# A change to a kernel

A Trainium2 kernel in raw Bass. Each change is traced through the code before it is run; then its result is given, and at the end why.

## The inputs

The reference program's inputs, by name, type and shape:

~~~text
x: float32 [64, 3, 96, 96]
cls_tok: float32 [1, 1, 192]
L0_tok_W: float32 [192, 768]
L0_tok_b: float32 [192]
L0_attn_W_Q: float32 [12, 192, 64]
L0_attn_b_Q: float32 [12, 64]
L0_attn_W_K: float32 [12, 192, 64]
L0_attn_b_K: float32 [12, 64]
L0_attn_W_V: float32 [12, 192, 64]
L0_attn_b_V: float32 [12, 64]
L0_attn_W_O: float32 [12, 64, 192]
L0_attn_b_O: float32 [192]
L0_ffn_gate_w: float32 [192, 8]
L0_ffn_gate_b: float32 [8]
L0_ffn_w1: float32 [8, 192, 768]
L0_ffn_b1: float32 [8, 768]
L0_ffn_w2: float32 [8, 768, 192]
L0_ffn_b2: float32 [8, 192]
~~~

## The kernel

This version passes the check below. Parts that the changes do not touch are left out, as marked.

~~~python
import concourse.bass as bass
from concourse import mybir
from contextlib import ExitStack
import math
def vit_tower_kernel(nc, xt, row_bias, bo_rows, tok_wt, w_qkv, b_qkv, w_o, gate_w, gate_b,
                     w1, b1, w2, b2, ident_in, out, NI, T, H):
    fp32, bf16 = mybir.dt.float32, mybir.dt.bfloat16
    fp32r = mybir.dt.float32r
    i32, u32 = mybir.dt.int32, mybir.dt.uint32
    ALU = mybir.AluOpType
    ACT = mybir.ActivationFunctionType
    AX = mybir.AxisListType
    P = 128
    NIT, P, KF, W2T = xt.shape
    D = row_bias.shape[1]
    HD = w_qkv.shape[1] // 3
    DH = HD // H
    E, F = b1.shape
    D1 = D - P
    G3 = 3
    TT = G3 * T
    NT = -(-NI // G3)
    NTOK = NI * T
    NPAD = NT * TT
    LAST = NTOK - (NT - 1) * TT
    HC = H // 2
    HB = 4
    NG = H // HB
    KH = F // P
    ROW = D + 2
    REGION = NTOK + P
    NTILE = (2 * NTOK - E) // P + E
    U = 4
# ... lines 34 to 41 left out
    with ctx:
        def sb(name, shape, dt=fp32):
            return ctx.enter_context(nc.sbuf_tensor(name, shape, dt))
        def sem(name):
            return ctx.enter_context(nc.semaphore(name))
        bank = [ctx.enter_context(nc.psum_tensor(f"bank{i}", [P, 512], fp32)) for i in range(8)]
        ident = sb("ident", [P, P])
        MK = T + G3
        member = sb("member", [P, TT], bf16)
        mask = sb("mask", [P, HB * TT], bf16)
        tri = sb("tri", [TT, TT], bf16)
        onesb = sb("onesb", [TT, P], bf16)
        mhalf = sb("mhalf", [TT, 1])
# ... lines 55 to 73 stand in the diff
        NX, KH0 = 4, 2
        XE = KF * W2T
        xin = [wb[:, n * XE:(n + 1) * XE].rearrange("p (k t) -> p k t", k=KF) for n in range(NX)]
        at = NX * XE
        wtok = wb[:, at:at + KF * D].rearrange("p (k d) -> p k d", k=KF)
        at += KF * D
# ... lines 80 to 87 stand in the diff
        memberf = wb[0:D1, at:at + TT]
        at += TT
        trif = wb[0:TT, at:at + TT]
        at += TT
        iotai = wb[:, at:at + E].bitcast(i32)
        at += E
        idtabi = wb[:, at:at + NT].bitcast(i32)
        at += NT
        assert at <= 2 * EF
        w1b = w1bs[:, 0:EF].rearrange("p (e f) -> p e f", e=E)
        w1bl = w1bs[:, :].bitcast(fp32r)[0:D1 + 2, 0:EF]
        w1bh = w1bs[:, :].bitcast(fp32r)[:, EF:2 * EF]
# ... lines 100 to 111 stand in the diff
        xq = [sb(f"xq{u}", [P, ROW]) for u in range(U)]
        rowtab, exptab = sb("rowtab", [1, NTILE], i32), sb("exptab", [1, NTILE], i32)
        padtab = sb("padtab", [1, E], i32)
        with ExitStack() as cb:
            def sbb(name, shape, dt=fp32):
                return cb.enter_context(nc.sbuf_tensor(name, shape, dt))
# ... lines 118 to 123 left out
            with nc.sbuf_tensor("qk", [P, HC, 2, W2T], fp32) as qk:
# ... lines 125 to 135 left out
            with nc.sbuf_tensor("zeros", [TT, D], fp32) as zeros:
                pass
            pr = [sbb(f"pr{j}", [TT, H, TT]) for j in range(2)]
            mx = [sbb(f"mx{j}", [TT, H]) for j in range(2)]
            rinv = [sbb(f"rinv{j}", [TT, H]) for j in range(2)]
            with (nc.sbuf_tensor("pt0", [TT, HB, TT], fp32) as pt0, nc.sbuf_tensor("pt1", [TT, HB, TT], fp32) as pt1,
                  nc.sbuf_tensor("pt2", [TT, HB, TT], fp32) as pt2):
# ... lines 143 to 152 left out
            with nc.sbuf_tensor("xn0", [TT, D], fp32) as xn0, nc.sbuf_tensor("xn1", [TT, D], fp32) as xn1:
# ... lines 154 to 176 left out
            tii, tif = sbb("tii", [1, NTILE], i32), sbb("tif", [1, NTILE])
            NEARLY, EARLYP = 12, 6
            assert 2 * TT * 2 * EARLYP - (P - 1) * E > (NEARLY - 1) * P and NEARLY % U == 0
            cmp, cmpt = sbb("cmp", [1, NEARLY, E]), sbb("cmpt", [1, NEARLY, E])
# ... lines 181 to 186 stand in the diff
            ebase = sbb("ebase", [TT, 2, 1])
            et, before = sbb("et", [1, NTILE]), sbb("before", [1, NTILE])
            used = sbb("used", [1, NTILE])
            rowf = sbb("rowf", [1, NTILE])
            tables, ld_w2, zeros_done, sub0_done = semb("tables"), semb("ld_w2"), semb("zeros_done"), semb("sub0_done")
            xq_in = [semb(f"xq_in{u}") for u in range(U)]
            ld_tokw, ld_bo, ld_rowb, ld_ident, ld_small = semb("ld_tokw"), semb("ld_bo"), semb("ld_rowb"), semb("ld_ident"), semb("ld_small")
            ld_wtop, ld_wlow, ld_wo = semb("ld_wtop"), semb("ld_wlow"), semb("ld_wo")
# ... lines 195 to 200 left out
            whi_done, wlo_done = semb("whi_done"), semb("wlo_done")
# ... lines 202 to 205 left out
            xt_out, xt_low, res_done, row1_done = semb("xt_out"), semb("xt_low"), semb("res_done"), semb("row1_done")
            qk_full, qk_out, v_full, v_out = semb("qk_full"), semb("qk_out"), semb("v_full"), semb("v_out")
            masked, even_done, scored, sub_done, exp_done, p_done = (semb("masked"), semb("even_done"), semb("scored"), semb("sub_done"),
# ... lines 209 to 222 left out
            sent = [semb(f"sent{u}") for u in range(U)]
            settled, added = semb("settled"), semb("added")
            NLOOP = NTILE // U
            YB = 4
            def y_bank(t):
                return 0 if isinstance(t, int) and t < YB else 7
            LASTP = NIT - 1
# ... lines 230 to 240 stand in the diff
                return 2 * n + g if g < 2 else 2 * HB + n
            block = cb.enter_context(nc.Block())
            @block.sync
            def _(sp):
                def load_x(n):
                    sp.dma_start(xin[n % NX], xt[n, :, :, :]).then_inc(x_in[n % NX], 16)
                def store_h2(t):
                    sp.wait_ge(h2_done, t + 1)
                    rows = real_rows(t)
                    sp.dma_start(acc[t * TT:t * TT + rows, :], h2[t % 2][0:rows, :]).then_inc(acc_w[t % 2], 16)
# ... lines 251 to 255 left out
                sp.dma_start(bcol[:, :], b_qkv[:, :]).then_inc(ld_bcol, 16)
                load_x(2)
                sp.dma_start(wtop, w_qkv[0:P, :]).then_inc(ld_wtop, 16)
                load_x(3)
                for n in range(NX, NIT):
                    sp.wait_ge(emb_done, 2 * (n - NX) + 2)
# ... lines 262 to 268 stand in the diff
                sp.dma_start(gw0[:, :], gate_w[0:P, :]).then_inc(ld_small, 16)
                sp.dma_start(gw1[0:D1, :], gate_w[P:D, :]).then_inc(ld_small, 16)
                sp.dma_start(gw1[D1:D1 + 1, :], gate_b.rearrange("(a e) -> a e", a=1)).then_inc(ld_small, 16)
# ... lines 272 to 276 left out
                sp.wait_ge(b1_ready, 1)
                for m in range(2):
# ... lines 279 to 292 stand in the diff
                sp.dma_start(w1b[D1:D1 + 2, :, :].rearrange("a e f -> a (e f)"), b1_split[:, :]).then_inc(b1_in, 16)
                def load_rows(t, u):
                    row = sp.value_load(rowtab[0:1, t:t + 1] if isinstance(t, int) else rowtab[0:1, bass.ds(t, 1)],
                                        min_val=0, max_val=E * REGION)
                    sp.dma_start(xq[u][:, :], queue[bass.ds(row, P), :]).then_inc(xq_in[u], 16)
# ... lines 298 to 300 left out
                def pad_rows(e0, e1):
                    for e in range(e0, e1):
                        row = sp.value_load(padtab[0:1, e:e + 1], min_val=e * REGION, max_val=e * REGION + NTOK)
                        sp.dma_start(queue[bass.ds(row, P), :], padrow[:, :]).then_inc(pad_w, 16)
                sp.wait_ge(tables, 1)
# ... lines 306 to 337 left out
            def _(pool):
# ... lines 339 to 398 left out
                pool.sem_inc(added, U)
                rstd_b(0)
                def add_rows(u, scaled):
                    pool.wait_ge(y_scaled, scaled)
                    pool.sem_inc(settled, 1)
                    nc.gpsimd.indirect_dma_start(
                        out=acc[:, :], out_offset=bass.IndirectOffsetOnAxis(idx[u][:, :], 0),
                        in_=yout[u][:, :], in_offset=None, bounds_check=NTOK + P - 1, oob_is_err=True,
                        compute_op=ALU.add).then_inc(sent[u], 16)
                def rows_added(i, u):
                    pool.wait_ge(sent[u], i * 16 + 16)
                    pool.sem_inc(added, 1)
# ... lines 411 to 416 left out
                send_rows(LASTP - 1, 0, 1)
# ... lines 418 to 420 left out
                rstd_b(NT - 1)
                for c in range(1, 4):
# ... lines 423 to 465 stand in the diff
                        nc.scalar.copy(vs[t % 2][:, b * H // 2:(b + 1) * H // 2, :],
                                       bank[b][0:TT, 0:HD // 2].rearrange("p (h e) -> p h e", e=DH)).then_inc(v_out, 1)
                def exp(t):
                    act.wait_ge(sub_done, t + 1)
                    nc.scalar.activation(pr[t % 2][:, :, :], pr[t % 2][:, :, :], ACT.Exp, scale=DH ** -0.5).then_inc(exp_done, 1)
                def pt_evac(t, g):
                    b = 5 + g % 2
                    act.wait_ge(pt_full, t * NG + g + 1)
                    nc.scalar.copy(pt[g][:, :, :].rearrange("p h k -> p (h k)"), bank[b][0:TT, 0:HB * TT]).then_inc(pt_out, 1)
                def zt_evac(t, part):
                    b, c0, n = ((6, 0, 4), (5, 4, 2))[part]
                    act.wait_ge(pv_full, 2 * t + part + 1)
                    nc.scalar.copy(zt[t % 2][:, c0:c0 + n, :].rearrange("p c t -> p (c t)"), bank[b][:, 0:n * TT]).then_inc(zt_out, 1)
                def x2_evac(i):
# ... lines 480 to 482 left out
                    nc.scalar.copy(x2t1[0:D1, :, :], both[0:D1, :, 1, :]).then_inc(x2_out, 1)
                def row_copies(i):
# ... lines 485 to 488 left out
                    nc.scalar.copy(xr[p][:, :, :, D + 1], ids).then_inc(row_done, 1)
                def high_b(e):
                    act.wait_ge(ld_w1b, 32)
                    nc.scalar.copy(w1bh[:, e * F:(e + 1) * F], w1b[:, e, :]).then_inc(hib_done, 1)
                def high_a(e, tiles, residuals=0):
                    act.wait_ge(ld_w1a, 16)
                    act.wait_ge(v_full, 2 * tiles)
                    if residuals:
                        act.wait_ge(h2_done, residuals)
                    nc.scalar.copy(w1ah[:, e * F:(e + 1) * F], w1a[:, e, :]).then_inc(hia_done, 1)
                def gelu(t):
                    act.wait_ge(h_full, t + 1)
                    for n in range(2):
                        last = nc.scalar.activation(hid[:, n * F // 2:(n + 1) * F // 2], bank[1 + n][:, 0:F // 2], ACT.Gelu)
                    last.then_inc(gelu_done, 1)
                def hidden_out(t):
                    act.wait_ge(ht_full, t * 2 + 2)
                    nc.scalar.copy(hidt[:, 4:KH, :], bank[4][:, 0:(KH - 4) * P]).then_inc(ht_act, 1)
                def scale(t, u):
                    act.wait_ge(y_added, t + 2)
                    act.wait_ge(added, t + 1)
                    nc.scalar.activation(yout[u][:, :], ysum[u % 2][:, :], ACT.Copy,
                                         scale=xq[u][:, D:D + 1]).then_inc(y_scaled, 1)
                act.dma_start(wtok[:, 0:KH0, :], tok_wt[:, 0:KH0, :]).then_inc(head_w, 16)
                act.dma_start(wtok[:, KH0:KF, :], tok_wt[:, KH0:KF, :]).then_inc(ld_tokw, 16)
# ... lines 514 to 530 stand in the diff
                    t0, t1 = 2 * i, 2 * i + 1
                    if i >= 1:
                        qk_evac(i + 1, 0)
                    pt_evac(t0, 0)
                    pt_evac(t0, 1)
                    if i >= 1:
# ... lines 537 to 550 stand in the diff
                        row_copies(i - 1)
                    if 1 <= i <= 4:
# ... lines 553 to 558 stand in the diff
                    pt_evac(t1, 2)
# ... lines 560 to 577 stand in the diff
                exp(NT - 1)
                zt_evac(NT - 2, 0)
                zt_evac(NT - 2, 1)
                gelu(0)
                x2_evac(LASTP - 1)
# ... lines 583 to 612 left out
            def _(dve):
                links = [0]
                def link(ins):
                    links[0] += 1
                    ins.then_inc(dve_link, 1)
                    dve.wait_ge(dve_link, links[0])
                def embed_out(t):
                    j = t % 2
                    dve.wait_ge(emb_done, t + 1)
                    nc.vector.tensor_tensor(res[t], bank[emb_bank(t)][0:TT, 0:D], rowb, ALU.add).then_inc(h_done, 1)
# ... lines 623 to 625 left out
                def embed_norm(t):
# ... lines 627 to 631 left out
                    nc.vector.tensor_scalar(xn[j][:, :], res[t], mva[j][:, 0:1], rsa[j][:, 0:1],
                                            ALU.subtract, ALU.mult).then_inc(xn_done, 1)
                def tokens_low(t):
                    i, j = divmod(t, 2)
# ... lines 636 to 655 stand in the diff
                    j = t % 2
                    dve.wait_ge(scored, t + 1)
                    for g in range(NG):
                        sv = bank[2 + g][0:TT, 0:HB * TT].rearrange("q (h k) -> q h k", h=HB)
                        last = nc.vector.reduce_max(mx[j][:, g * HB:(g + 1) * HB], sv, AX.X)
                    link(last)
                    for g in range(NG):
                        sv = bank[2 + g][0:TT, 0:HB * TT].rearrange("q (h k) -> q h k", h=HB)
                        mb = mx[j][:, g * HB:(g + 1) * HB].rearrange("q (h o) -> q h o", o=1).to_broadcast([TT, HB, TT])
                        last = nc.vector.tensor_tensor(pr[j][:, g * HB:(g + 1) * HB, :], sv, mb, ALU.subtract)
                    last.then_inc(sub_done, 1)
# ... lines 667 to 709 left out
                def route(i):
# ... lines 711 to 713 left out
                    for j in range(2):
                        last = nc.vector.max(mx8[:, j, :], lg[:, j, :])
                    link(last)
                    nc.vector.tensor_tensor(dl[:, :, :], mx8[:, :, 1:2], mx8[:, :, 0:1], ALU.subtract).then_inc(dl_done, 1)
                    for j in range(2):
                        last = nc.vector.max_index(ix8[:, j, :], mx8[:, j, :], lg[:, j, :])
# ... lines 720 to 726 left out
                    nc.vector.tensor_tensor(mskb[:, :, :], msk[:, :, 0, :], msk[:, :, 1, :], ALU.add).then_inc(mask_done, 1)
                def slots(i):
# ... lines 729 to 732 left out
                    nc.vector.tensor_tensor(slot0[:, :], bank[7][:, 2 * E:3 * E], slot0[:, :], ALU.add).then_inc(rank_out, 1)
                    for n in range(2):
                        last = nc.vector.tensor_tensor(sel[:, :, n, :], msk[:, :, n, :], s8[:, :, :], ALU.mult)
# ... lines 736 to 739 left out
                    link(nc.vector.tensor_scalar(den[:, :, :], el[:, :, :], 1.0, None, ALU.add))
                    link(nc.vector.reciprocal(xr[p][:, :, 0, D:D + 1], den[:, :, :]))
                    nc.vector.tensor_tensor(xr[p][:, :, 1, D:D + 1], el[:, :, :], xr[p][:, :, 0, D:D + 1],
                                            ALU.mult).then_inc(slot_done, 1)
                def low_b(e):
# ... lines 745 to 751 stand in the diff
                    nc.vector.tensor_tensor(w1al[:, e * F:(e + 1) * F], w1a[:, e, :],
                                            w1ah[:, e * F:(e + 1) * F].bitcast(fp32), ALU.subtract)
# ... lines 754 to 756 left out
                def tiles_of(offset, dst):
                    link(nc.vector.tensor_tensor(cntf[:, :], offset[:, :], slot0[0:1, :], ALU.add))
# ... lines 759 to 778 left out
                def early_tables():
# ... lines 780 to 784 left out
                    nc.vector.tensor_copy(exptab[:, n], et[:, n]).then_inc(tables, 1)
# ... lines 786 to 795 left out
                def late_places():
                    place(NLATE, cmp2[:, :, :], cmpt2[:, :, :], weight)
                def late_tables():
                    n, late = slice(0, NLATE), slice(NEARLY, NTILE)
                    nc.vector.tensor_scalar(used[:, n], et[:, n], float(E), float(P), ALU.is_lt, ALU.mult)
                    link(nc.vector.scalar_tensor_tensor(rowf[:, n], tif[:, n], done[:, 0:1], before[:, n], ALU.add, ALU.subtract))
# ... lines 802 to 807 stand in the diff
                    v = u % 2
                    dve.wait_ge(xt_full, t + 1)
                    nc.vector.tensor_copy(xh0[v][:, :], bank[0][:, 0:P])
                    nc.vector.tensor_copy(xh1[v][0:D1, :], bank[0][0:D1, P:2 * P]).then_inc(link_c, 1)
                    nc.vector.tensor_copy(xhl[v][0:D1, :], bank[0][0:D1, P:2 * P]).then_inc(link_c, 1)
                    dve.wait_ge(link_c, t * 2 + 2)
                    nc.vector.tensor_tensor(xl0[v][:, :], bank[0][:, 0:P], xh0[v][:, :].bitcast(fp32), ALU.subtract)
                    nc.vector.tensor_tensor(xhl[v][D1:P, :], bank[0][0:D1, P:2 * P], xh1[v][0:D1, :].bitcast(fp32),
                                            ALU.subtract).then_inc(xt_ready, 1)
# ... lines 817 to 819 left out
                def add_bias(t, i, u):
                    e = dve.value_load(exptab[0:1, t:t + 1] if isinstance(t, int) else exptab[0:1, bass.ds(t, 1)],
                                       min_val=0, max_val=E - 1)
                    dve.wait_ge(xq_in[u], i * 16 + 16)
                    dve.wait_ge(added, t + 1)
# ... lines 825 to 827 left out
                    nc.vector.tensor_tensor(ysum[u % 2][:, :], bank[y_bank(t)][:, 0:D],
                                            b2s[:, :, :].rearrange("p e d -> p (e d)")[:, bass.ds(e * D, D)],
                                            ALU.add).then_inc(y_added, 1)
                nc.vector.memset(zeros[:, :], 0.0).then_inc(zeros_done, 1)
                nc.vector.memset(x2t1[D1:D1 + 1, :, :], 1.0).then_inc(row1_done, 1)
# ... lines 833 to 843 left out
                nc.vector.tensor_copy(tif[:, :], tii[:, :]).then_inc(const_dve, 1)
                dve.wait_ge(ld_rowb, 16)
                for s in range(FIRSTS + 1):
# ... lines 847 to 850 left out
                        embed_norm(s - 1)
                    if s == 2:
# ... lines 853 to 859 stand in the diff
                tokens_low(NT - 4)
                embed_norm(NT - 2)
# ... lines 862 to 864 left out
                for i in range(LASTP):
                    t0, t1 = 2 * i, 2 * i + 1
                    sub_max(t1)
                    if i == 0:
                        dve.wait_ge(ld_bo, 16)
                        dve.wait_ge(bo_full, 1)
                        nc.vector.tensor_tensor(bo[:, :], bank[7][0:TT, 0:D], bo[:, :], ALU.add).then_inc(bo_done, 1)
# ... lines 872 to 876 left out
                        nc.vector.tensor_tensor(b1hl[:, 1, :].bitcast(fp32r), b1r[:, :], b1hl[:, 0, :],
                                                ALU.subtract).then_inc(b1_ready, 1)
# ... lines 879 to 886 left out
                        low_b(2 * i - 4)
                    if i >= 1:
# ... lines 889 to 897 stand in the diff
                    norm_probs(t1 + 1, lambda: o_norm(t0))
                    if i >= 1:
                        slots(i - 1)
                    if i == EARLYP:
                        early_counts()
                    if i == EARLYP + 1:
# ... lines 904 to 913 stand in the diff
                dve.wait_ge(tables, 1)
                for v in range(2):
                    nc.vector.memset(xh1[v][D1:D1 + 2, :].bitcast(fp32), 1.0)
                dve.sem_inc(y_added, 1)
                dve.sem_inc(xt_ready, 1)
# ... lines 919 to 954 left out
                dve.wait_ge(tables, 3)
# ... lines 956 to 965 left out
            def _(pe):
                mm = nc.tensor.matmul
                def embed(t):
                    n, j = divmod(t, 2)
                    if t == 0:
                        pe.wait_ge(head_x, 16)
                        pe.wait_ge(head_w, 16)
# ... lines 973 to 979 stand in the diff
                        if t == 0 and k == KH0:
                            pe.wait_ge(ld_tokw, 16)
                            pe.wait_ge(x_in[0], 16)
                        last = mm(bank[emb_bank(t)][0:TT, 0:D], xin[n % NX][:, k, j * TT:(j + 1) * TT],
                                  wtok[:, k, :], start=(k == 0), stop=(k == KF - 1))
                    last.then_inc(emb_done, 1)
                def turn_tokens(t):
                    j = t % 2
                    pe.wait_ge(xn_done, t + 1)
                    if t >= 2:
# ... lines 990 to 1031 stand in the diff
                    pe.wait_ge(ld_wo, 16)
                    pe.wait_ge(xt_low, NT)
                    for c in range(HC):
                        last = mm(bank[7][0:TT, 0:D], zt[0][:, c, :], wo[:, c, :], start=(c == 0), stop=(c == HC - 1))
                    last.then_inc(bo_full, 1)
                def scores(t):
                    i, j = divmod(t, 2)
                    pe.wait_ge(qk_out, 2 * (i + 1) * HC)
                    if t >= 1:
                        pe.wait_ge(sub_done, t)
                    def mask_group(g, r):
                        rows = slice(r * D1, r * D1 + MK)
                        return mm(bank[2 + g][0:TT, 0:HB * TT], member[rows, :], mask[rows, :], start=True, stop=True)
                    def head(g, n):
                        h = head_of(g, n)
                        rows = slice(DH * (h % 2), DH * (h % 2 + 1))
                        q = qk[rows, h // 2, 0, j * TT:(j + 1) * TT]
                        k = qk[rows, h // 2, 1, j * TT:(j + 1) * TT]
                        return mm(bank[2 + g][0:TT, n * TT:(n + 1) * TT], q, k, start=False, stop=True,
                                  skip_group_check=True)
# ... lines 1052 to 1063 left out
                    for n in range(2):
                        head(0, 2 + n)
                        last = head(2, 1 + 2 * n)
# ... lines 1067 to 1138 left out
                def up(t, u):
# ... lines 1140 to 1142 left out
                    for n in range(2):
# ... lines 1144 to 1146 left out
                        cols = bass.ds(e * F + n * F // 2, F // 2)
# ... lines 1148 to 1151 left out
                        last = mm(o, xh1[v][:, :], w1bl[:, cols], start=False, stop=True)
                    last.then_inc(h_full, 1)
                def turn_hidden(t):
                    pe.wait_ge(gelu_done, t + 2)
                    for k in range(KH):
                        last = nc.tensor.transpose(bank[3 + k // 4][:, (k % 4) * P:(k % 4 + 1) * P],
                                                   hid[:, k * P:(k + 1) * P], ident[:, :])
                        if k in (3, KH - 1):
                            last.then_inc(ht_full, 1)
                w2_f = w2s[:, :, :, :].rearrange("p e k d -> p (e k d)")
                def down(t):
# ... lines 1163 to 1168 left out
                    for k in range(KH):
                        last = mm(bank[y_bank(t)][:, 0:D], hidt[:, k, :], w2_f[:, bass.ds(e * (KH * D) + k * D, D)],
                                  start=(k == 0), stop=(k == KH - 1))
                    last.then_inc(y_full, 1)
                pe.wait_ge(zeros_done, 1)
                for n in range(5):
                    mm(bank[3][0:TT, 0:D], zeros[:, 0:TT], zeros[:, :], start=True, stop=True)
                for s in range(NT):
                    embed(s)
                    if s == 2:
                        pe.wait_ge(ld_ident, 16)
# ... lines 1180 to 1204 stand in the diff
                pe.wait_ge(h_done, NT)
                pe.wait_ge(xt_low, NT - 1)
                for i in range(LASTP):
                    t0, t1 = 2 * i, 2 * i + 1
                    if i >= 1:
                        qk_proj(i + 1, 0)
                    pt_job(t0, 0)
                    pt_job(t0, 1)
                    if i >= 1:
# ... lines 1214 to 1221 stand in the diff
                        x2_job(i - 1)
                    pv_job(t0)
# ... lines 1224 to 1348 left out
~~~

## The check

Each version is built for the chip and then run in the instruction-level simulator with its race detector on. The run must end, and the outputs must be finite and agree with the reference within bounds. A version can fail by a data race, a semaphore race, a deadlock, NaN or inf, wrong values, a read of memory that it has not written, or a refusal by the build. The simulator fills memory that was never written with NaN and refuses most reads of bytes that still belong to an earlier tile.

## Change 1, to the kernel above

~~~diff
--- before.py
+++ after.py
@@ -55,19 +55,22 @@
         iota8 = sb("iota8", [P, E])
         idtab = sb("idtab", [P, NT])
         slot0 = sb("slot0", [P, E])
-        XP = 4 * NPAD
+        NXP = 2
+        XP = NXP * NPAD
         EF = E * F
-        with nc.sbuf_tensor("xpar", [P, XP], fp32) as xpar, nc.sbuf_tensor("resid", [P, NT * D], fp32) as resid:
+        FRONT = 2 * NPAD
+        with (nc.sbuf_tensor("front", [P, FRONT], fp32) as front, nc.sbuf_tensor("xpar", [P, XP], fp32) as xpar,
+              nc.sbuf_tensor("resid", [P, NT * D], fp32) as resid):
             pass
-        w1as = sb("w1as", [P, XP + NT * D])
-        XHI, XLO, XHL, XH1 = range(4)
-        xparts = xpar[:, :].rearrange("p (i n t) -> p i n t", i=NIT, n=4)
-        xp = xpar[:, :].bitcast(fp32r).rearrange("p (i n t) -> p i n t", i=NIT, n=4)
+        w1as = sb("w1as", [P, FRONT + XP + NT * D])
+        XHI, XLO = range(NXP)
+        xparts = xpar[:, :].rearrange("p (i n t) -> p i n t", i=NIT, n=NXP)
+        xp = xpar[:, :].bitcast(fp32r).rearrange("p (i n t) -> p i n t", i=NIT, n=NXP)
         res = [resid[0:TT, t * D:(t + 1) * D] for t in range(NT)]
         w1a = w1as[:, 0:EF].rearrange("p (e f) -> p e f", e=E)
         w1al = w1as[:, :].bitcast(fp32r)[:, 0:EF]
         w1ah = w1as[:, :].bitcast(fp32r)[:, EF:2 * EF]
-        assert 2 * EF <= XP + NT * D
+        assert 2 * EF <= FRONT + XP + NT * D
         with nc.sbuf_tensor("wb", [P, 2 * EF], fp32) as wb:
             pass
         w1bs = sb("w1bs", [P, 2 * EF])
@@ -80,8 +83,6 @@
         rowb = wb[0:TT, at:at + D]
         at += D
         wtop = wb[:, at:at + 3 * HD]
-        at += 3 * HD
-        wlow = wb[:, at:at + 3 * HD]
         at += 3 * HD
         maskf = wb[0:D1, at:at + HB * TT]
         at += HB * TT
@@ -100,12 +101,16 @@
         bcol = sb("bcol", [P, 3 * HC])
         wo = sb("wo", [P, HC, D])
         gw0, gw1 = sb("gw0", [P, E]), sb("gw1", [D1 + 1, E])
-        WHI, WLO, WHH, WL1 = range(4)
-        with nc.sbuf_tensor("wpq", [P, 4, 2 * HD], fp32r) as wpq, nc.sbuf_tensor("wpv", [P, 4, HD], fp32r) as wpv:
+        WHI, WLO = range(2)
+        with (nc.sbuf_tensor("wpv", [P, 2, HD], fp32r) as wpv, nc.sbuf_tensor("wvl", [P, HD // 2], fp32) as wvl,
+              nc.sbuf_tensor("xlow", [P, NIT, W2T], fp32) as xlow, nc.sbuf_tensor("wpq", [P, 2, 2 * HD], fp32r) as wpq,
+              nc.sbuf_tensor("wql", [P, 2, HC // 2, P], fp32) as wql):
             pass
         w2s = sb("w2s", [P, E, KH, D])
-        W2E = 4 * 2 * HD // (KH * D)
-        assert 4 * 3 * HD <= E * KH * D
+        W2V = 2
+        assert W2V * KH * D >= 5 * HD // 2 + W2T + 16 and E * KH * D >= 15 * HD // 2 + NPAD + 32
+        def x1(i):
+            return xlow[:, NIT - 1 - i, :]
         def wp(part, r0, r1, c0, c1):
             return wpq[r0:r1, part, c0:c1] if c1 <= 2 * HD else wpv[r0:r1, part, c0 - 2 * HD:c1 - 2 * HD]
         b2s = sb("b2s", [P, E, D])
@@ -181,6 +186,9 @@
             NLATE = NTILE - NEARLY
             cmp2, cmpt2 = (pr[j][0:1, :, :].rearrange("a h k -> a (h k)")[:, 0:NLATE * E].rearrange("a (t e) -> a t e", e=E)
                            for j in range(2))
+            held, heldf = (pr[j][0:1, :, :].rearrange("a h k -> a (h k)")[:, NLATE * E:NLATE * (E + 2)]
+                           for j in range(2))
+            held, heldf, same = held.bitcast(i32)[:, 0:NLATE], heldf[:, 0:NLATE], heldf[:, NLATE:2 * NLATE]
             full, done = sbb("full", [1, E]), sbb("done", [1, E])
             step_done, rest_n = sbb("step_done", [1, E]), sbb("rest_n", [1, E])
             weight = sbb("weight", [1, E])
@@ -230,11 +238,9 @@
             def o_bank(t):
                 return 6 if t == NT - 2 else 7
             FIRSTQ, FIRSTS = 14, 20
-            def qk_banks(i, c):
-                return (2, 3) if c % 2 and not (i == 1 and c < 3) else (0, 1)
             def emb_bank(t):
                 return 5 if t % 2 else 4 if t < FIRSTS else 0
-            WORDER = (0, 1, 3, 4, 2, 5)
+            NC2 = HC // 2
             def real_rows(t):
                 return TT if t < NT - 1 else LAST
             def head_of(g, n):
@@ -262,7 +268,10 @@
                     load_x(n)
                     if n == NX:
                         for r in range(2):
-                            sp.dma_start(wlow[r * D1:(r + 1) * D1, :], w_qkv[P:D, :]).then_inc(ld_wlow, 16)
+                            rows, c0 = slice(r * D1, (r + 1) * D1), 2 * HD + r * HD // 2
+                            low = w_qkv[P:D, 0:2 * HD].rearrange("k (c r e) -> k c r e", r=2, e=P)
+                            sp.dma_start(wql[rows, :, :, :].rearrange("k n c e -> k (n c) e"), low[:, :, r, :]).then_inc(ld_wlow, 16)
+                            sp.dma_start(wvl[rows, :], w_qkv[P:D, c0:c0 + HD // 2]).then_inc(ld_wlow, 16)
                     if n == NX + 1:
                         sp.dma_start(bo[:, :], bo_rows[:, :]).then_inc(ld_bo, 16)
                 sp.dma_start(wo[:, :, :], w_o[:, :, :]).then_inc(ld_wo, 16)
@@ -279,14 +288,14 @@
                     sp.dma_start(b1_split[m, :].rearrange("(p n) -> p n", p=P), b1hl[:, m, :]).then_inc(b1_w, 16)
                 sp.wait_ge(emb_done, NT)
                 sp.wait_ge(h_done, NT)
-                sp.wait_ge(wlo_done, 12)
+                sp.wait_ge(wlo_done, 6)
                 sp.wait_ge(const_dve, 1)
                 for r in range(2):
                     sp.dma_start(w1b[r * D1:(r + 1) * D1, :, :], w1[P:D, :, :]).then_inc(ld_w1b, 16)
                 for t in range(18):
                     store_h2(t)
-                    if t == 12:
-                        sp.wait_ge(v_full, 28)
+                    if t == 8:
+                        sp.wait_ge(v_full, 12)
                         sp.dma_start(w1a[:, :, :], w1[0:P, :, :]).then_inc(ld_w1a, 16)
                 sp.wait_ge(b1_w, 32)
                 sp.wait_ge(hib_done, E)
@@ -423,43 +432,51 @@
                     send_rows(LASTP - 1, c, c + 1)
                 gate_exp(LASTP)
                 for t in range(1, NEARLY):
-                    rows_added((t - 1) // U, (t - 1) % U)
+                    if t + 1 < NEARLY:
+                        rows_added((t - 1) // U, (t - 1) % U)
+                    else:
+                        pool.wait_ge(sent[(t - 1) % U], (t - 1) // U * 16 + 16)
                     add_rows(t % U, t + 3)
                     if t <= 4:
                         send_rows(LASTP, t - 1, t)
-                rows_added((NEARLY - 1) // U, (NEARLY - 1) % U)
                 for j in range(2):
                     pool.wait_ge(acc_w[j], 16 * NIT)
+                pool.wait_ge(tables, 3)
                 pool.wait_ge(w_acc0, 16)
                 with pool.Fori(NEARLY // U, NLOOP) as i:
                     for u in range(U):
+                        if u < 2:
+                            pool.wait_ge(sent[u + 2], i * 16)
+                        else:
+                            pool.wait_ge(sent[u - 2], i * 16 + 16)
+                        pool.sem_inc(added, 1)
+                        count = pool.value_load(held[0:1, bass.ds(i * U + (u - NEARLY), 1)],
+                                                min_val=16 * (NEARLY // U - 1), max_val=16 * NLOOP)
+                        pool.wait_ge(sent[(u - 1) % U], count)
+                        pool.sem_inc(settled, 1)
                         add_rows(u, i * U + (u + 3))
-                        rows_added(i, u)
+                rows_added(NLOOP - 1, U - 2)
+                rows_added(NLOOP - 1, U - 1)
             @block.scalar
             def _(act):
                 def weights_high(n):
-                    m = WORDER[n]
-                    cols = slice(m % 3 * HD, (m % 3 + 1) * HD)
-                    if m < 3:
-                        act.wait_ge(ld_wtop, 16)
-                        nc.scalar.copy(wp(WHI, 0, P, cols.start, cols.stop), wtop[:, cols]).then_inc(whi_done, 1)
-                    else:
-                        act.wait_ge(ld_wlow, 32)
-                        nc.scalar.copy(wp(WHH, 0, P, cols.start, cols.stop), wlow[:, cols]).then_inc(whi_done, 1)
+                    cols = slice(n * HD, (n + 1) * HD)
+                    act.wait_ge(ld_wtop, 16)
+                    nc.scalar.copy(wp(WHI, 0, P, cols.start, cols.stop), wtop[:, cols]).then_inc(whi_done, 1)
                 def tokens_high(t):
                     i, j = divmod(t, 2)
                     cols = slice(j * TT, (j + 1) * TT)
                     act.wait_ge(lt_done, t + 1)
                     src = bank[6 + t % 2]
                     nc.scalar.copy(xp[:, i, XHI, cols], src[:, 0:TT])
-                    nc.scalar.copy(xp[0:D1, i, XH1, cols], src[0:D1, P:P + TT])
-                    nc.scalar.copy(xp[0:D1, i, XHL, cols], src[0:D1, P:P + TT])
-                    nc.scalar.copy(xp[D1:P, i, XH1, cols], src[0:D1, P:P + TT]).then_inc(xt_out, 1)
-                def qk_evac(i, c):
-                    act.wait_ge(qk_full, i * HC + c + 1)
-                    for n, b in enumerate(qk_banks(i, c)):
-                        nc.scalar.activation(qk[:, c, n, :], bank[b][:, 0:W2T], ACT.Identity,
-                                             bias=bcol[:, n * HC + c:n * HC + c + 1]).then_inc(qk_out, 1)
+                    nc.scalar.copy(x1(i)[0:D1, cols], src[0:D1, P:P + TT])
+                    nc.scalar.copy(x1(i)[D1:P, cols], src[0:D1, P:P + TT]).then_inc(xt_out, 1)
+                def qk_evac(i, p):
+                    act.wait_ge(qk_full, i * NC2 + p + 1)
+                    for c in (2 * p, 2 * p + 1):
+                        for n in range(2):
+                            nc.scalar.activation(qk[:, c, n, :], bank[c % 2][:, n * W2T:(n + 1) * W2T], ACT.Identity,
+                                                 bias=bcol[:, n * HC + c:n * HC + c + 1]).then_inc(qk_out, 1)
                 def v_evac(t):
                     act.wait_ge(v_full, 2 * t + 2)
                     for b in range(2):
@@ -514,17 +531,16 @@
                 act.wait_ge(ld_bcol, 16)
                 for s in range(2, NT):
                     tokens_high(s - 2)
-                    if 5 <= s < 11:
+                    if 5 <= s < 8:
                         weights_high(s - 5)
-                    if FIRSTQ <= s < FIRSTQ + HC:
-                        qk_evac(0, s - FIRSTQ)
+                    if s in range(FIRSTQ, FIRSTQ + HC, 2):
+                        qk_evac(0, (s - FIRSTQ) // 2)
                 exp(0)
                 v_evac(0)
                 tokens_high(NT - 2)
                 qk_evac(1, 0)
+                tokens_high(NT - 1)
                 qk_evac(1, 1)
-                tokens_high(NT - 1)
-                qk_evac(1, 2)
                 act.sem_inc(gelu_done, 1)
                 act.sem_inc(y_scaled, 2)
                 for i in range(LASTP):
@@ -537,14 +553,11 @@
                         qk_evac(i + 1, 1)
                         exp(t1)
                     pt_evac(t0, 2)
-                    for c in range(2 if i >= 1 else 3, HC):
-                        qk_evac(i + 1, c)
+                    qk_evac(i + 1, 2)
                     if i == 0:
                         exp(t1)
                     if i >= 1:
                         x2_evac(i - 1)
-                    if i == LASTP - 1:
-                        act.dma_start(w2s[:, 0:W2E, :, :], w2[:, 0:W2E, :, :]).then_inc(ld_w2, 16)
                     zt_evac(t0, 0)
                     zt_evac(t0, 1)
                     if i >= 1:
@@ -553,6 +566,8 @@
                         high_b(2 * i - 2)
                         high_b(2 * i - 1)
                     v_evac(t1)
+                    if i == LASTP - 1:
+                        act.dma_start(w2s[:, W2V:E, :, :], w2[:, W2V:E, :, :]).then_inc(ld_w2, 16)
                     pt_evac(t1, 0)
                     pt_evac(t1, 1)
                     exp(t1 + 1)
@@ -560,18 +575,19 @@
                     v_evac(t1 + 1)
                     zt_evac(t1, 0)
                     zt_evac(t1, 1)
+                    if i == 6:
+                        high_a(5, 12, 6)
+                        high_a(0, 12)
                     if i == 7:
-                        high_a(5, 16, 6)
-                        high_a(6, 16, 10)
-                        high_a(0, 16)
+                        high_a(6, 14, 10)
+                        high_a(1, 14)
                     if i == 8:
-                        high_a(7, 16, 14)
-                        high_a(1, 18)
+                        high_a(7, 14, 14)
+                        high_a(2, 18)
                     if i == 9:
-                        high_a(2, 20)
+                        high_a(3, 20)
                 v_evac(NT - 1)
-                act.dma_start(w2s[:, W2E:E, :, :], w2[:, W2E:E, :, :]).then_inc(ld_w2, 16)
-                high_a(3, NT)
+                act.dma_start(w2s[:, 0:W2V, :, :], w2[:, 0:W2V, :, :]).then_inc(ld_w2, 16)
                 high_a(4, NT, 2)
                 for g in range(NG):
                     pt_evac(NT - 2, g)
@@ -636,20 +652,14 @@
                     cols = slice(j * TT, (j + 1) * TT)
                     src = bank[6 + t % 2]
                     dve.wait_ge(xt_out, t + 1)
-                    nc.vector.tensor_tensor(xp[:, i, XLO, cols], src[:, 0:TT], xparts[:, i, XHI, cols], ALU.subtract)
-                    nc.vector.tensor_tensor(xp[D1:P, i, XHL, cols], src[0:D1, P:P + TT], xparts[0:D1, i, XH1, cols],
+                    nc.vector.tensor_tensor(xp[:, i, XLO, cols], src[:, 0:TT], xparts[:, i, XHI, cols],
                                             ALU.subtract).then_inc(xt_low, 1)
                 def weights_low(n):
-                    m = WORDER[n // 2]
                     dve.wait_ge(whi_done, n // 2 + 1)
-                    c0 = m % 3 * HD + n % 2 * HD // 2
+                    c0 = n * HD // 2
                     c1 = c0 + HD // 2
-                    if m < 3:
-                        nc.vector.tensor_tensor(wp(WLO, 0, P, c0, c1), wtop[:, c0:c1],
-                                                wp(WHI, 0, P, c0, c1).bitcast(fp32), ALU.subtract).then_inc(wlo_done, 1)
-                    else:
-                        nc.vector.tensor_tensor(wp(WL1, 0, P, c0, c1), wlow[:, c0:c1],
-                                                wp(WHH, 0, P, c0, c1).bitcast(fp32), ALU.subtract).then_inc(wlo_done, 1)
+                    nc.vector.tensor_tensor(wp(WLO, 0, P, c0, c1), wtop[:, c0:c1],
+                                            wp(WHI, 0, P, c0, c1).bitcast(fp32), ALU.subtract).then_inc(wlo_done, 1)
                 def residual(t):
                     nc.vector.tensor_tensor(res[t], res[t], bo[:, :], ALU.add).then_inc(res_done, 1)
                 def sub_max(t):
@@ -745,7 +755,7 @@
                     dve.wait_ge(hib_done, e + 1)
                     nc.vector.tensor_tensor(w1bl[0:D1, e * F:(e + 1) * F], w1b[0:D1, e, :],
                                             w1bh[0:D1, e * F:(e + 1) * F].bitcast(fp32), ALU.subtract)
-                HIGH_A = (5, 6, 0, 7, 1, 2, 3, 4)
+                HIGH_A = (5, 0, 6, 1, 7, 2, 3, 4)
                 def low_a(n):
                     e = HIGH_A[n]
                     dve.wait_ge(hia_done, n + 1)
@@ -802,6 +812,13 @@
                     link(nc.vector.tensor_tensor(rowf[:, n], rowf[:, n], used[:, n], ALU.mult))
                     link(nc.vector.scalar_tensor_tensor(rowf[:, n], et[:, n], float(REGION), rowf[:, n], ALU.mult, ALU.add))
                     nc.vector.tensor_copy(rowtab[:, late], rowf[:, n])
+                    nc.vector.memset(same[:, 0:1], 0.0)
+                    nc.vector.tensor_scalar(held, tii[:, NEARLY - 1:NTILE - 1], 2, None, ALU.arith_shift_right)
+                    link(nc.vector.tensor_tensor(same[:, 1:NLATE], et[:, 1:NLATE], et[:, 0:NLATE - 1], ALU.is_equal))
+                    link(nc.vector.tensor_tensor(same, same, used[:, n], ALU.mult))
+                    nc.vector.tensor_scalar(same, same, 16.0 / P, -16.0, ALU.mult, ALU.add)
+                    link(nc.vector.tensor_scalar(heldf, held, 16.0, None, ALU.mult))
+                    link(nc.vector.tensor_tensor(held, heldf, same, ALU.subtract))
                     link(nc.vector.tensor_scalar(before[:, n], et[:, n], float(E - 1), None, ALU.min))
                     nc.vector.tensor_copy(exptab[:, late], before[:, n]).then_inc(tables, 1)
                 def rows_in(t, u):
@@ -853,7 +870,7 @@
                         dve.wait_ge(ld_bcol, 16)
                         nc.vector.tensor_copy(zt[0][:, :, :], bcol[:, 2 * HC:3 * HC].rearrange(
                             "p (c o) -> p c o", o=1).to_broadcast([P, HC, TT])).then_inc(bvrep_done, 1)
-                    if 6 <= s < 18:
+                    if 6 <= s < 12:
                         weights_low(s - 6)
                 sub_max(0)
                 embed_out(NT - 1)
@@ -889,9 +906,8 @@
                         route(i - 1)
                     if i == EARLYP + 1:
                         early_places()
-                    if i >= 8:
-                        for n in range(2) if i == 8 else range(3, 5):
-                            low_a(n)
+                    if 7 <= i <= 9:
+                        low_a(2 * i - 14)
                     sub_max(t1 + 1)
                     o_out(t0)
                     residual(t0 + 3)
@@ -904,10 +920,8 @@
                         early_tables()
                     if 2 <= i <= 5:
                         low_b(2 * i - 3)
-                    if i == 8:
-                        low_a(2)
-                    if i == 9:
-                        low_a(5)
+                    if 7 <= i <= 9:
+                        low_a(2 * i - 13)
                 low_a(6)
                 low_a(7)
                 dve.wait_ge(scored, NT)
@@ -973,7 +987,7 @@
                     elif j == 0:
                         pe.wait_ge(x_in[n % NX], 16 * (n // NX + 1))
                     if t == FIRSTS:
-                        pe.wait_ge(qk_out, 2 * (HC - 1))
+                        pe.wait_ge(qk_out, 2 * HC)
                     elif t >= 2:
                         pe.wait_ge(h_done, t - 1)
                     for k in range(KF):
@@ -990,42 +1004,39 @@
                         pe.wait_ge(xt_low, t - 1)
                     nc.tensor.transpose(bank[6 + j][:, 0:TT], xn[j][:, 0:P], ident[0:TT, 0:TT])
                     nc.tensor.transpose(bank[6 + j][0:D1, P:P + TT], xn[j][:, P:D], ident[0:TT, 0:TT]).then_inc(lt_done, 1)
-                STEPS = ((WHI, XHI), (WLO, XHI), (WHI, XLO), (WHH, XHL))
+                STEPS = ((WHI, XHI), (WLO, XHI), (WHI, XLO))
                 HALVES = (slice(0, D1), slice(D1, P))
-                def qk_proj(i, c):
-                    banks = qk_banks(i, c)
-                    if banks[0] == 2:
-                        if i >= 1:
-                            pe.wait_ge(sub_done, 2 * i)
-                        if c >= 3 and qk_banks(i, c - 2) == banks:
-                            pe.wait_ge(qk_out, 2 * (i * HC + c - 1))
-                    elif c >= 1:
-                        before = c - 1 if qk_banks(i, c - 1) == banks else c - 2
-                        pe.wait_ge(qk_out, 2 * (i * HC + before + 1))
+                def qk_proj(i, p):
+                    if p >= 1:
+                        pe.wait_ge(qk_out, 2 * i * HC + 4 * p)
                     elif i >= 1:
                         pe.wait_ge(v_out, 4 * (i - 1) + 2)
-                    cols = [slice(n * HD + c * P, n * HD + (c + 1) * P) for n in range(2)]
+                    for c in (2 * p, 2 * p + 1):
+                        for n in range(2):
+                            cols = slice(n * HD + c * P, n * HD + (c + 1) * P)
+                            for m, (w, x) in enumerate(STEPS):
+                                mm(bank[c % 2][:, n * W2T:(n + 1) * W2T], wpq[:, w, cols], xp[:, i, x, :],
+                                   start=(n == 0 and m == 0), stop=False, skip_group_check=(n == 1))
                     for n in range(2):
-                        for m, (w, x) in enumerate(STEPS):
-                            mm(bank[banks[n]][:, 0:W2T], wpq[:, w, cols[n]], xp[:, i, x, :], start=(m == 0), stop=False)
-                    for n, rows in enumerate(HALVES):
-                        last = mm(bank[banks[n]][:, 0:W2T], wpq[rows, WL1, cols[n]], xp[rows, i, XH1, :], start=False, stop=True)
+                        for r, rows in enumerate(HALVES):
+                            last = mm(bank[r][:, n * W2T:(n + 1) * W2T], wql[rows, n, p, :], x1(i)[rows, :],
+                                      start=False, stop=True, skip_group_check=(n == 1))
                     last.then_inc(qk_full, 1)
                 def v_proj(t):
                     i, j = divmod(t, 2)
                     if t == 0:
-                        pe.wait_ge(qk_out, 2 * (HC - 1))
+                        pe.wait_ge(qk_out, 2 * HC)
                     elif j == 0 or i == LASTP:
                         pe.wait_ge(v_out, 2 * t)
                     else:
-                        pe.wait_ge(qk_out, 2 * ((i + 2) * HC - 1))
+                        pe.wait_ge(qk_out, 2 * (i + 2) * HC)
                     toks = slice(j * TT, (j + 1) * TT)
                     cols = [slice(b * HD // 2, (b + 1) * HD // 2) for b in range(2)]
                     for b in range(2):
                         for m, (w, x) in enumerate(STEPS):
                             mm(bank[b][0:TT, 0:HD // 2], xp[:, i, x, toks], wpv[:, w, cols[b]], start=(m == 0), stop=False)
                     for b, rows in enumerate(HALVES):
-                        last = mm(bank[b][0:TT, 0:HD // 2], xp[rows, i, XH1, toks], wpv[rows, WL1, cols[b]], start=False, stop=True)
+                        last = mm(bank[b][0:TT, 0:HD // 2], x1(i)[rows, toks], wvl[rows, :], start=False, stop=True)
                     last.then_inc(v_full, 2)
                 def bo_job():
                     pe.wait_ge(bvrep_done, 1)
@@ -1180,25 +1191,25 @@
                     if s >= 2:
                         turn_tokens(s - 2)
                     if s == FIRSTQ:
-                        pe.wait_ge(whi_done, 4)
-                        pe.wait_ge(wlo_done, 8)
+                        pe.wait_ge(whi_done, 2)
+                        pe.wait_ge(wlo_done, 4)
+                        pe.wait_ge(ld_wlow, 64)
                         pe.wait_ge(const_dve, 1)
                         pe.wait_ge(xt_low, 2)
-                    if FIRSTQ <= s < FIRSTQ + HC:
-                        qk_proj(0, s - FIRSTQ)
+                    if s in range(FIRSTQ, FIRSTQ + HC, 2):
+                        qk_proj(0, (s - FIRSTQ) // 2)
                     if s == FIRSTS:
                         pe.wait_ge(h_done, FIRSTS - 1)
                         scores(0)
-                pe.wait_ge(whi_done, 6)
-                pe.wait_ge(wlo_done, 12)
+                pe.wait_ge(whi_done, 3)
+                pe.wait_ge(wlo_done, 6)
                 pe.wait_ge(h_done, FIRSTS + 1)
                 v_proj(0)
                 scores(1)
                 turn_tokens(NT - 2)
                 qk_proj(1, 0)
+                turn_tokens(NT - 1)
                 qk_proj(1, 1)
-                turn_tokens(NT - 1)
-                qk_proj(1, 2)
                 pe.wait_ge(ld_wo, 16)
                 pe.wait_ge(ld_small, 64)
                 pe.wait_ge(row1_done, 1)
@@ -1214,8 +1225,7 @@
                         qk_proj(i + 1, 1)
                         o_job(t0 - 1)
                     pt_job(t0, 2)
-                    for c in range(2 if i >= 1 else 3, HC):
-                        qk_proj(i + 1, c)
+                    qk_proj(i + 1, 2)
                     if i == 0:
                         bo_job()
                     if i >= 1:
~~~

### Trace

1. Hunks in order.
   - `front` is added ahead of `xpar`, `xpar` drops from four parts to two, and `w1as` becomes `FRONT + XP + NT * D`.
   - `wlow` leaves `wb`.
   - `wpq` and `wpv` drop to two parts, and `wvl`, `xlow`, `wql` and `x1(i)` are new under `w2s`.
   - `held`, `heldf` and `same` are new in `pr`.
   - `qk_banks` and `WORDER` are removed.
   - SP: four `ld_wlow` loads, `wlo_done` 6, and the `w1a` load at t == 8.
   - Pool: `added` lags, and there is a data-dependent wait on `sent`.
   - ACT: weights, tokens, `qk_evac` by pairs, `high_a` order, and the `w2` loads.
   - DVE: lows, `HIGH_A`, and the `held` table.
   - PE: `qk_proj` and `v_proj` with plain fp32 low rows.

2. Sizes. The writes from `D1` to `P` force D1 = 64, D = 192. `zt` columns 4 + 2 give HC = 6, HD = 768. `HIGH_A` gives E = 8, and KH = 6 fits banks 3 and 4, so F = 768. `embed_out(NT - 1)` after s = 20 gives NT = 22, NIT = 11. With 64 images, `NTILE` divisible by U and TT > 101, T = 37 fits: TT = 111, W2T = 222, NPAD = 2442, NTILE = 44, NLATE = 32. Asserts: 2304 >= 1920 + 238; 9216 >= 5760 + 2474; 12288 <= 13992. All hold.

3. Does `w1a` overwrite live token parts? It covers floats 0:6144. `xpar` starts at 4884, with 444 floats per pair, so pairs 0 to 2 are hit. `sp.wait_ge(v_full, 12)` means v_proj 0..5, exactly pairs 0..2. Closed.

4. `high_a(e)` writes 6144 + 768e onward. e=0 ends at 6912 (pair 4, needs 10, waits 12). e=1 ends at 7680 (pair 6, waits 14). e=2 ends at 8448, 12 floats into pair 8 (waits 18). e=3 ends at 9216 (pair 9, waits 20). e=4 reaches pair 10 and res 0, 1 (waits NT and 2). e=5, 6, 7 reach res 5, 9, 13 (waits 6, 10, 14). The ACT order 5,0,6,1,7,2,3,4 equals `HIGH_A`. DVE takes n = 0,1 at i = 7, 2,3 at 8, 4,5 at 9, then 6 and 7; ACT has finished 2, 4, 6 of them by the ends of 6, 7, 8. No cycle.

5. Do the overlay pieces line up? `front` is 19536 bytes, which is 610.5 units of 32, while the old `xpar` was 39072 = 1221 units. If the raw allocator rounds each tensor to 32 bytes, `resid` ends at 56000 while `w1as` ends at 55968. The last 8 columns of `res[21]` would then share bytes with the start of `wb`, where `w1b` is loaded after `h_done` NT. If it packs to 16 bytes or less, nothing moves. No printed line states the rounding, so this stays an unresolved risk. Under `w2s` the slack of 16 and 32 floats covers either case.

6. The `w2s` overlay. `wpv` is 0:1536, `wvl` to 1920, and `xlow` slot 0 (pair 10) to 2142. The first load, `w2s[:, W2V:E]`, starts at 2304 and hits slot 1 (pair 9) and `wpq`, `wql`. It follows `v_evac(t1)` with t1 = 19, so v_full >= 40, and `qk_evac(10, 2)` came before it. v_proj 20 and 21 read only below 2142. The rest is loaded after `v_evac(NT - 1)`. Closed.

7. Low weights. `low` views chunk 2c + r; with (n c) = 3n + p that is n*6 + 2p + r. PE uses `wql[rows, n, p, :]` into `bank[r]`, and c = 2p + r has bank c % 2 = r. The `wvl` half r is used for bank r. Both operands of these products are fp32: `wql` or `wvl` against `xlow`. PE waits `ld_wlow` 64 = 4 x 16. `xlow` halves are written by ACT before `xt_out`, which DVE waits on before `xt_low`, which PE waits on. The dropped residual parts are replaced by a full-precision product.

8. PSUM in `qk_proj`. Each bank holds two column ranges, 444 of 512 floats. `start=(n == 0 and m == 0)` clears the bank's bits once; n = 1 finds clear bits and overwrites, then accumulates. This is the Trainium skill's first idiom for two groups in one bank (PSUM page), with disjoint columns. The half-row products put row tile 0 only in bank 0 and row tile 64 only in bank 1.

9. Counts. `qk_evac` gives 4 increments, three times: 12 = 2*HC per pair. `qk_proj(1, 1)` waits 12 + 4, and ACT has `qk_evac(1, 0)` before `tokens_high(NT - 1)`. `qk_proj(i, 0)` waits v_out 4(i-1)+2, which is v_proj(2i-2), the last user of banks 0 and 1. `v_proj(2i+1)` waits 12(i+2). `embed(20)` waits 12, given by the evac at s = 18. In loop i = 0 PE's `qk_proj(1, 2)` waits 20, given in the prologue. No deadlock.

10. Weights counts: whi 3 at s = 5, 6, 7; wlo 6 at s = 6..11; PE waits 2 and 4, then 3 and 6; SP waits 6 before the `w1b` load. Closed.

11. Pool. Before the loop `added` is 4 + 10 = 14, and tile 10 is waited on without an increment. Tile 12 (i=3, u=0) waits sent[2] >= 48, tile 10; tile 13 waits sent[3] >= 48, tile 11; tile 14 waits sent[0] >= 64, tile 12. At tile t, `added` = t + 3, while `scale(t)` needs t + 1. The end brings 14 + 32 + 2 = 48. Each `sent[u]` has one transfer in flight, as tile t-4 was waited on at t-2.

12. `held`: for tile t it is 16*((t-1)>>2), plus 16 unless tiles t and t-1 have one expert and are used. Tile 12: 2*16 + 16 = 48 because `same[:, 0:1]` is 0. Tile 43: 160 or 176, inside the bounds 32..176. So two accumulates overlap only within one expert, where a token occurs once, and padding sits only in its last tile. The Trainium skill (DMA page) says an accumulate beside another on the same bytes loses writes; here the rows differ. A race check that took the whole of `acc` would object, but the base's back-to-back `send_rows` lines are left out.

13. The `held` chain on DVE: each dependent read follows a `link`, and the last write is linked before the copy that increments `tables`. Pool waits `tables` 3, as DVE does. `held` uses columns 256..287 of `pr[0]`, past `cmp2`. The extra `settled` increment has no printed waiter; left-out lines could hold one.

14. Weighing: all printed counts and lifetimes close. The riskiest new access is the unwaited accumulate in the loop, closed by `pool.wait_ge(sent[(u - 1) % U], count)`. The remaining doubts are the rounding of `front` and `xpar` in step 5 (a race or wrong values in `res[21]`) and how the race detector treats indirect writes. A pass is the more likely result.

Verdict before the run: it passes the check (chance of passing: 66 in 100).

### Result

The version read memory that it had not written, or went out of bounds.

~~~text
RuntimeError: Attempt to read data for sbuf tensor resid (id: 17) accessed memory that's potentially conflicting with
  - w1bs (line 44, 
~~~

## Trying a fix

Step 5 found this fault. The message's `resid`, conflicting with `w1bs`, is its 55968 to 56000 overlap: the last 8 columns of `res[21]`, so each tensor is rounded to 32 bytes. The message is cut after "line 44,". One tensor for both pieces restores 1221 whole units.

~~~diff
--- before.py
+++ after.py
@@ -60,11 +60,11 @@
         EF = E * F
         FRONT = 2 * NPAD
-        with (nc.sbuf_tensor("front", [P, FRONT], fp32) as front, nc.sbuf_tensor("xpar", [P, XP], fp32) as xpar,
+        with (nc.sbuf_tensor("xpar", [P, FRONT + XP], fp32) as xpar,
               nc.sbuf_tensor("resid", [P, NT * D], fp32) as resid):
             pass
         w1as = sb("w1as", [P, FRONT + XP + NT * D])
         XHI, XLO = range(NXP)
-        xparts = xpar[:, :].rearrange("p (i n t) -> p i n t", i=NIT, n=NXP)
-        xp = xpar[:, :].bitcast(fp32r).rearrange("p (i n t) -> p i n t", i=NIT, n=NXP)
+        xparts = xpar[:, FRONT:FRONT + XP].rearrange("p (i n t) -> p i n t", i=NIT, n=NXP)
+        xp = xpar[:, :].bitcast(fp32r)[:, FRONT:FRONT + XP].rearrange("p (i n t) -> p i n t", i=NIT, n=NXP)
         res = [resid[0:TT, t * D:(t + 1) * D] for t in range(NT)]
         w1a = w1as[:, 0:EF].rearrange("p (e f) -> p e f", e=E)
~~~

With one tensor of 39072 bytes, `resid` starts at float 9768 and ends at 55968, exactly where `w1as` ends. The token parts still start at float 4884, so the waits of steps 3 and 4 still fit, and no space is added. The patch brings only a slice before a rearrange, as the `wb` views have. The first fault may hide a race report on the overlapping accumulates or a refusal of the register-valued wait on `sent`; a pass remains somewhat more likely. Chance of passing: 66 in 100.

The patched version passed the check.

The pass confirms that keeping the freed pieces in one tensor ends the conflict, a cure on a layout argument; the patched version was not run on a chip. It gives up only `front` as a separate tensor. "so each tensor is rounded to 32 bytes" is too strong: the refusal rules out 16 bytes or less, and 32 fits, but the message gives no size. The byte counts rest on the sizes of step 2, which fit the code. `xlow` is not a whole number of units either; its overlay has slack.

## Why change 1 failed

A covering tensor has to reach the end of the last rounded member beneath it, not the sum of the declared sizes, where the tensor placed after it is used while that member is live. The rule comes from the message and the arithmetic. Before the change the single `xpar` was a whole number of units, so the two ends met. At the failing addresses a chip would be harmed too: the `w1b` load replaces residual columns, and `residual(21)`, called at i = 9, then writes back over the same bytes of `w1bs`.

The trace in hindsight. Step 5 computed the overlap, then stopped at "No printed line states the rounding, so this stays an unresolved risk", and step 14 ranked a pass above it. Its "all printed counts and lifetimes close" was false: the end of `resid` lay in `w1bs`. The printed asserts spoke for rounding: `W2V * KH * D >= 5 * HD // 2 + W2T + 16` and `+ NPAD + 32` leave slack in the other overlay, while `w1as = sb("w1as", [P, FRONT + XP + NT * D])` has none.

Steps 3 and 4 used unrounded starts. With rounding to 32 bytes `xpar` in the failing version starts at float 4888, not 4884; `w1a` still reaches pairs 0 to 2 only, and e=2 reaches 8 floats into pair 8, not 12; its wait of 18 holds either way. In the patched version the token parts start at float 4884, as steps 3 and 4 have it.

The doubts of steps 12 and 13, the overlapping accumulates and the extra `settled` increment, are untouched by the patch, and the check passed with both.

To carry over. When an overlay made of freed raw tensors gains or splits a member, round every member up to the allocator's unit before adding (32 bytes fits this refusal), and require the covering tensor's end to reach the last member's end, or see that the tensor placed after it is not touched while that member is live. A possible overlap of bytes that code which always runs would read and overwrite should weigh heavily against a pass.
